# A change to a kernel

A Trainium2 kernel in raw Bass for eight cores. Each change is traced through the code before it is run; then its result is given, and at the end why.

## The inputs

From the reference program:

~~~python
kernel_name = 'mk_adj_resnorm_d1_adj_r2_9a4e15'
_drawn_inputs = setup_inputs
def setup_inputs(seed: int=0):
    np.random.seed(seed)
    _w = jnp.asarray
    def _rec_inputs():
        import jax
        import jax.numpy as jnp
        _gk = jax.random.key(seed)
        x = 7.22e-05 + 1 * jax.random.normal(jax.random.fold_in(_gk, 1), (128, 128, 512), jnp.float32)
        _a = jax.random.bernoulli(jax.random.fold_in(_gk, 2), 0.03125, (128, 128, 128))
        _a = jnp.logical_or(_a, jnp.eye(128, dtype=bool))
        adj = _a.astype(jnp.int32)
        return (x, adj)
    x, adj = _rec_inputs()
    def _L0_gnn_setup():
        import jax, jax.numpy as jnp
        import numpy as np
        import math
        D_MODEL = 512
        N_HEADS = 16
        D_HEAD = D_MODEL // N_HEADS
        B, S = (4, 1024)
        key = jax.random.key(seed)
        ks = jax.random.split(key, 10)
        x = jax.random.normal(ks[0], (B, S, D_MODEL), dtype=jnp.float32)
        mask = jax.random.randint(ks[1], (B, S, S), 0, 2, dtype=jnp.int32)
        eye = jnp.eye(S, dtype=jnp.int32)[None]
        mask = jnp.maximum(mask, eye)
        std = 1.0 / math.sqrt(D_MODEL)
        Wq = jax.random.normal(ks[2], (D_MODEL, D_MODEL), dtype=jnp.float32) * std
        Wk = jax.random.normal(ks[3], (D_MODEL, D_MODEL), dtype=jnp.float32) * std
        Wv = jax.random.normal(ks[4], (D_MODEL, D_MODEL), dtype=jnp.float32) * std
        Wo = jax.random.normal(ks[5], (D_MODEL, D_MODEL), dtype=jnp.float32) * std
        bq = jnp.zeros((D_MODEL,), dtype=jnp.float32)
        bk = jnp.zeros((D_MODEL,), dtype=jnp.float32)
        bv = jnp.zeros((D_MODEL,), dtype=jnp.float32)
        bo = jnp.zeros((D_MODEL,), dtype=jnp.float32)
        return {'x': x, 'mask': mask, 'Wq': Wq, 'bq': bq, 'Wk': Wk, 'bk': bk, 'Wv': Wv, 'bv': bv, 'Wo': Wo, 'bo': bo}
    _L0_gnn_all = _L0_gnn_setup()
    _L0_gnn_in = {k: v for k, v in _L0_gnn_all.items() if k in ('Wq', 'bq', 'Wk', 'bk', 'Wv', 'bv', 'Wo', 'bo')}
    del _L0_gnn_all
    return {'x': x, 'adj': adj, 'L0_gnn_Wq': _L0_gnn_in['Wq'], 'L0_gnn_bq': _L0_gnn_in['bq'], 'L0_gnn_Wk': _L0_gnn_in['Wk'], 'L0_gnn_bk': _L0_gnn_in['bk'], 'L0_gnn_Wv': _L0_gnn_in['Wv'], 'L0_gnn_bv': _L0_gnn_in['bv'], 'L0_gnn_Wo': _L0_gnn_in['Wo'], 'L0_gnn_bo': _L0_gnn_in['bo']}
def setup_inputs(seed=0):
    import zlib
    import numpy as np
    out = dict(_drawn_inputs(seed))
    spreads = {'L0_gnn_bq': (0.0, 0.1),
     'L0_gnn_bk': (0.0, 0.1),
     'L0_gnn_bv': (0.0, 0.1),
     'L0_gnn_bo': (0.0, 0.1)}
    factors = {}
    for name, (base, spread) in spreads.items():
        noise = np.random.default_rng([zlib.crc32(name.encode()), seed]).standard_normal(out[name].shape)
        drawn = base * np.exp(spread * noise) if base else spread * noise
        out[name] = jnp.asarray(drawn.astype(out[name].dtype))
    for name, factor in factors.items():
        out[name] = (out[name] * factor).astype(out[name].dtype)
    return out
~~~

## The kernel

This version passes the check below. Lines that stand in the diff are not repeated here, as marked.

~~~python
from contextlib import ExitStack
import concourse.bass as bass
import numpy as np
from concourse import mybir
ALU = mybir.AluOpType
ACT = mybir.ActivationFunctionType
F32 = mybir.dt.float32
F32R = mybir.dt.float32r
I32 = mybir.dt.int32
AX_X = mybir.AxisListType.X
NCORES = 8
P = 128
GB = 4
# ... lines 14 to 20 stand in the diff
    HC = H // KC
    TOK = GB * S
    NG = NB // GB
    SCALE = float(DH) ** -0.5
    assert S == P and KC == GB == HC == 4 and NB % GB == 0 and NG >= 2 and NG % 2 == 0
    NU = NG * KC
    K, Q, V, O = range(4)
    A, B = range(2)
    ROW_SLOTS = 6
    V_SLOTS = 7
# ... lines 31 to 37 stand in the diff
        def bank(name, shape):
            return ctx.enter_context(nc.psum_tensor(name, shape, F32))
        def sem(name):
            return ctx.enter_context(nc.semaphore(name))
# ... lines 42 to 47 stand in the diff
        q_all = sb("q_all", [P, 2, TOK])
        v = sb("v", [P, V_SLOTS, D])
        probs = [sb(f"probs{i}", [P, H, S]) for i in range(2)]
        probsT = sb("probsT", [P, H, S])
        oT_hi = sb("oT_hi", [P, OT_SLOTS, TOK], F32R)
        oT_lo = sb("oT_lo", [P, OT_SLOTS, TOK], F32R)
        rows = sb("rows", [P, ROW_SLOTS, D])
# ... lines 55 to 64 stand in the diff
        inv_sum = sb("inv_sum", [P, 2, H])
        moments = sb("moments", [P, GB, 6])
        mean_var = sb("mean_var", [P, GB, 2])
        var_eps = sb("var_eps", [P, GB])
        rstd = sb("rstd", [P, GB])
        minus_half = sb("minus_half", [P, 1])
        eps = sb("eps", [P, 1])
        scores = bank("scores", [P, HC, GB * S])
        pT_bank = [bank(f"pT_bank{i}", [P, HC * S]) for i in range(2)]
        kq_bank = bank("kq_bank", [P, TOK])
# ... lines 75 to 88 stand in the diff
        q_done, q_ready = sem("q_done"), sem("q_ready")
        scores_done, masked, max_ready = sem("scores_done"), sem("masked"), sem("max_ready")
        exp_ready, inv_ready, probs_ready = sem("exp_ready"), sem("inv_ready"), sem("probs_ready")
        pT_done, pT_ready = sem("pT_done"), sem("pT_ready")
        mask_ready, v_done, v_ready = sem("mask_ready"), sem("v_done"), sem("v_ready")
        o_done, o_hi_ready, o_lo_ready = sem("o_done"), sem("o_hi_ready"), sem("o_lo_ready")
        y_done, bo_added, y_added = sem("y_done"), sem("bo_added"), sem("y_added")
# ... lines 96 to 105 stand in the diff
            return rows[:, c, :] if g == 1 else x_raw[:, c % 2, :]
        def v_batch(u, slot):
            r = u % KC
            if u < 2:
                b = 2 * u + slot
            elif r == 3:
                b = u + 2 + slot
            elif (r, slot) in ((0, A), (2, B)):
                b = u + 3 - r // 2
            else:
                return None
            return b if b < NB else None
        def o_batch(u, slot):
            r = u % KC
            if u >= KC and (r == 1 or (r, slot) in ((0, B), (2, A))):
                return u - 4 + (r == 2 or (r, slot) == (1, B))
            return None
        def o_batches(u):
            return [o_batch(u, slot) for slot in (A, B) if o_batch(u, slot) is not None]
        def o_bank(b, slot=None):
            if b < FINAL:
                return pT_bank[slot][:]
            return kq_bank[:] if b == FINAL else scores[:, b - FINAL - 1, :]
        def oT_cells(u):
            return oT_hi[:, u % OT_SLOTS, :], oT_lo[:, u % OT_SLOTS, :]
        def ot_bank(half):
            return scores[:, HC - 1, :] if half == 1 else oy_bank[:]
        def ot_cols(half):
            return slice(0, TOK) if half is None else slice(half * TOK // 2, (half + 1) * TOK // 2)
        def qk_bank(u, which):
            return oy_bank if (u, which) == (0, Q) else kq_bank
        def row_slot(b):
            return b % ROW_SLOTS
        def row_uses(b):
            return b // ROW_SLOTS + 1
        def row_cells(b):
            return rows[:, row_slot(b), :]
        def heads(i):
            return slice(HC * i, HC * (i + 1))
        def upto(eng, semaphore, count):
# ... lines 146 to 163 stand in the diff
            def load_adj(b):
# ... lines 165 to 208 stand in the diff
            load_x(2, 1)
            for u in range(3, NU):
                if u >= KC and u + 4 < NB:
                    load_adj(u + 4)
                for b in o_batches(u - 1):
                    store(b)
                for g, c in splits_x(u):
                    if c < 2:
                        load_x(g, c + 2)
                    elif g + 1 < NG:
                        load_x(g + 1, c - 2)
                if u + 1 < NB:
                    load_rows(u + 1)
            for b in range(FINAL, NB):
                store(b)
            for slot in range(ROW_SLOTS):
# ... lines 225 to 230 stand in the diff
                                        xT_hi[g % 2][:, c, :].bitcast(F32),
                                        ALU.subtract).then_inc(xT_lo_ready, 1)
            def mask(b):
                g, i = divmod(b, GB)
                pool.wait_ge(adj_loaded[i], 16 * (g + 1))
                upto(pool, masked, KC * KC * (g - 1))
                nc.gpsimd.tensor_scalar(mask_add[:, g % 2, i, :], adj_in[:, i, :], 0.0, MASKED,
                                        ALU.is_equal, ALU.mult).then_inc(mask_ready, 1)
            def add_bo(b):
                if b == 0:
                    pool.wait_ge(bo_loaded, 16)
                pool.wait_ge(rows_loaded[row_slot(b)], 16 * row_uses(b))
                nc.gpsimd.tensor_tensor(row_cells(b), row_cells(b), bo_all[:],
                                        ALU.add).then_inc(bo_added, 1)
            def inverse_deviation(b):
                cell = slice(b % GB, b % GB + 1)
                pool.wait_ge(mean_ready, b + 1)
                nc.gpsimd.tensor_tensor(var_eps[:, cell], mean_var[:, b % GB, 1:2], eps[:],
                                        ALU.add).then_inc(var_ready, 1)
                pool.wait_ge(var_ready, b + 1)
                nc.gpsimd.tensor_tensor(rstd[:, cell], var_eps[:, cell], minus_half[:],
                                        ALU.pow).then_inc(rstd_ready, 1)
            nc.gpsimd.memset(ident[:], 0.0).then_inc(cleared, 1)
            pool.wait_ge(cleared, 1)
            nc.gpsimd.affine_select(out=ident[:], in_=ident[:], compare_op=ALU.not_equal, fill=1.0, base=0,
                                    pattern=[[-1, P]], channel_multiplier=1).then_inc(ident_ready, 1)
            nc.gpsimd.memset(minus_half[:], -0.5).then_inc(cleared, 1)
            nc.gpsimd.memset(eps[:], EPS).then_inc(cleared, 1)
# ... lines 259 to 275 stand in the diff
                    add_bo(u + 1)
            for b in range(FINAL, NB):
                inverse_deviation(b)
        @block.scalar
# ... lines 280 to 287 stand in the diff
                nc.scalar.activation(xT_hi[g % 2][:, c, :], x_staged(g, c), ACT.Copy).then_inc(xT_hi_ready, 1)
            def k_out(u):
                c = u % KC
# ... lines 291 to 297 stand in the diff
                for h in range(HC * i, HC * (i + 1)):
                    last = nc.scalar.activation(probs[two][:, h, :], probs[two][:, h, :], ACT.Exp,
                                                bias=neg_max[:, two, h:h + 1],
                                                accum_out=exp_sum[:, two, h:h + 1])
                last.then_inc(exp_ready, 1)
            def probsT_out(u, i):
                act.wait_ge(pT_done, GB * u + i + 1)
                if u == 0:
                    act.wait_ge(xT_lo_first, KC)
                upto(act, o_done, u)
                nc.scalar.activation(probsT[:, heads(i), :].rearrange("p h q -> p (h q)"), pT_bank[i % 2][:],
                                     ACT.Copy).then_inc(pT_ready, 1)
            def oT_high(u, half=None):
# ... lines 311 to 357 stand in the diff
                exps(u, 1)
                oT_high(u - 1)
                exps(u, 2)
                exps(u, 3)
# ... lines 362 to 370 stand in the diff
            exps(LAST, 3)
            for i in range(GB):
                probsT_out(LAST, i)
            oT_high(LAST, 0)
            oT_high(LAST, 1)
        @block.vector
# ... lines 377 to 389 stand in the diff
                                        xT_hi[g % 2][:, c, :].bitcast(F32),
                                        ALU.subtract).then_inc(xT_lo_first, 1)
            def q_out(u):
# ... lines 393 to 400 stand in the diff
                    dve.wait_ge(mask_ready, GB * g + i + 1)
                dve.wait_ge(scores_done, u + 1)
                if (u, i) == (0, 0):
                    dve.wait_ge(w_lo_ready[K], 2)
                    dve.wait_ge(w_lo_ready[Q], 2)
                if (u, i) == (1, 0):
                    dve.wait_ge(w_lo_ready[V], KC)
                upto(dve, pT_done, GB * (u - 2) + i + 1)
                nc.vector.tensor_tensor(probs[u % 2][:, heads(i), :],
                                        scores[:, :, i * S:(i + 1) * S],
                                        mask_add[:, g % 2, i, :].unsqueeze(1).broadcast_to([P, HC, S]),
                                        ALU.add).then_inc(masked, 1)
            def maxima(u, i):
                two = u % 2
                dve.wait_ge(masked, GB * u + i + 1)
                nc.vector.tensor_reduce(neg_max[:, two, heads(i)], probs[two][:, heads(i), :], axis=AX_X,
                                        op=ALU.max, negate=True).then_inc(max_ready, 1)
            def masked_maxima(u, i):
                masked_scores(u, i)
                masked_scores(u, i + 1)
                maxima(u, i)
                maxima(u, i + 1)
            def normalise(u, i):
                two = u % 2
                dve.wait_ge(exp_ready, GB * u + i + 1)
                nc.vector.reciprocal(inv_sum[:, two, heads(i)], exp_sum[:, two, heads(i)]).then_inc(inv_ready, 1)
                dve.wait_ge(inv_ready, GB * u + i + 1)
                nc.vector.tensor_tensor(probs[two][:, heads(i), :], probs[two][:, heads(i), :],
                                        inv_sum[:, two, heads(i)].unsqueeze(2).broadcast_to([P, HC, S]),
                                        ALU.mult).then_inc(probs_ready, 1)
            def oT_low(u, half=None):
# ... lines 432 to 444 stand in the diff
                nc.vector.tensor_tensor(row_cells(b), o_bank(b, slot), row_cells(b),
                                        ALU.add).then_inc(y_added, 1)
            def moments_of(b):
                dve.wait_ge(y_added, b + 1)
                nc.vector.bn_stats(moments[:, b % GB, :], row_cells(b)).then_inc(moments_ready, 1)
            def mean_and_variance(b):
                dve.wait_ge(moments_ready, b + 1)
                nc.vector.bn_aggr(mean_var[:, b % GB, :], moments[:, b % GB, :]).then_inc(mean_ready, 1)
            def result(b):
                cell = b % GB
                dve.wait_ge(rstd_ready, b + 1)
                nc.vector.tensor_scalar(row_cells(b), row_cells(b), mean_var[:, cell, 0:1],
                                        rstd[:, cell:cell + 1], ALU.subtract, ALU.mult).then_inc(normed, 1)
            def evict(u, slot):
                if v_batch(u, slot) is not None:
                    v_out(v_batch(u, slot), slot)
# ... lines 461 to 504 stand in the diff
                    evict(u - 1, B)
                for b in o_batches(u - 1):
                    moments_of(b)
                    mean_and_variance(b)
                for b in o_batches(u - 1):
                    result(b)
                masked_maxima(u, 0)
                masked_maxima(u, 2)
                q_out(u + 1)
                oT_low(u - 1)
# ... lines 515 to 533 stand in the diff
                residual(b)
                moments_of(b)
                mean_and_variance(b)
                if b > FINAL:
                    result(b - 1)
            result(NB - 1)
        @block.tensor
        def _(pe):
            def three_passes(dst, left, right, ready=None, chunks=range(KC)):
                for c in chunks:
                    if ready is not None:
                        ready(c)
                    for a, b in ((0, 0), (0, 1), (1, 0)):
                        last = nc.tensor.matmul(dst, left[a](c), right[b](c), start=(c == 0 and a == b),
# ... lines 548 to 568 stand in the diff
                elif u > 1:
                    pe.wait_ge(q_ready, u)
                project(u, K, k_done)
            def q_of(u):
                if u > 0:
                    pe.wait_ge(k_ready, u + 1)
                project(u, Q, q_done)
            def v_of(b, u, slot):
                g, cols = b // GB, slice(b % GB * S, (b % GB + 1) * S)
                upto(pe, pT_ready, GB * (u - 1) + 3 + slot)
                def ready(c):
                    if b == 0:
                        pe.wait_ge(w_lo_ready[V], c + 1)
                    x_ready(g, c)
                three_passes(pT_bank[slot][:],
                             [lambda c: xT_hi[g % 2][:, c, cols], lambda c: xT_lo[g % 2][:, c, cols]],
                             [lambda c: w_hi[V][:, c, :], lambda c: w_lo[V][:, c, :]],
                             ready if b % GB == 0 else None).then_inc(v_done, 1)
            def scores_of(u):
                pe.wait_ge(k_ready, u + 1)
                pe.wait_ge(q_ready, u + 1)
                upto(pe, masked, GB * u)
                for i in range(GB):
                    cols = slice(i * S, (i + 1) * S)
                    for j in range(HC):
                        head = slice(DH * j, DH * (j + 1))
                        last = nc.tensor.matmul(scores[:, j, cols], q_all[head, u % 2, cols], k_all[head, u % 2, cols],
                                                start=True, stop=True, tile_position=(DH * j, 0))
                last.then_inc(scores_done, 1)
            def probs_transposed(u, i):
                pe.wait_ge(probs_ready, GB * u + i + 1)
                if i >= 2:
                    pe.wait_ge(pT_ready, GB * u + i - 1)
                elif v_batch(u, i) is not None:
                    pe.wait_ge(v_ready, v_batch(u, i) + 1)
                elif o_batch(u, i) is not None:
                    pe.wait_ge(y_added, o_batch(u, i) + 1)
                else:
                    upto(pe, pT_ready, GB * (u - 1) + 3 + i)
                for j in range(HC):
                    last = nc.tensor.transpose(pT_bank[i % 2][:, j * S:(j + 1) * S],
                                               probs[u % 2][:, HC * i + j, :], ident[:])
                last.then_inc(pT_done, 1)
            def attention_out(u, half=None):
                g, c = divmod(u, KC)
                pe.wait_ge(v_ready, GB * (g + 1))
                if u == 0:
                    pe.wait_ge(q_ready, 1)
                else:
                    pe.wait_ge(o_lo_ready, u)
                for i in range(GB) if half is None else (2 * half, 2 * half + 1):
                    pe.wait_ge(pT_ready, GB * u + i + 1)
                    for j in range(HC):
                        h = HC * c + j
                        last = nc.tensor.matmul(ot_bank(half)[DH * j:DH * (j + 1), i * S:(i + 1) * S],
                                                v[:, (GB * g + i) % V_SLOTS, DH * h:DH * (h + 1)],
                                                probsT[:, HC * i + j, :],
                                                start=True, stop=True, tile_position=(0, DH * j))
                last.then_inc(o_done, 1)
            def output_projection(b, slot=None, chunks=range(KC)):
                g, cols = b // GB, slice(b % GB * S, (b % GB + 1) * S)
                def ready(c):
                    if b == 0:
                        pe.wait_ge(w_lo_ready[O], c + 1)
                    pe.wait_ge(o_lo_ready, KC * g + c + 1 + (b >= NB - GB // 2 and c == KC - 1))
                last = three_passes(o_bank(b, slot),
                                    [lambda c: oT_cells(KC * g + c)[0][:, cols],
                                     lambda c: oT_cells(KC * g + c)[1][:, cols]],
                                    [lambda c: w_hi[O][:, c, :], lambda c: w_lo[O][:, c, :]],
                                    ready if b % GB == 0 or b >= FINAL else None, chunks)
                if KC - 1 in chunks:
                    last.then_inc(y_done, 1)
            def fill(u, slot):
                if v_batch(u, slot) is not None:
                    v_of(v_batch(u, slot), u, slot)
                if o_batch(u, slot) is not None:
                    upto(pe, pT_ready, GB * (u - 1) + 3 + slot)
                    output_projection(o_batch(u, slot), slot)
# ... lines 647 to 654 stand in the diff
            fill(0, A)
# ... lines 656 to 661 stand in the diff
                probs_transposed(u - 1, 2)
                probs_transposed(u - 1, 3)
                q_of(u + 1)
                if u > 1:
# ... lines 666 to 678 stand in the diff
                output_projection(b, None, (0, 1))
            for b in range(FINAL, NB):
                output_projection(b, None, (2,))
            for i in range(GB):
                probs_transposed(LAST, i)
            attention_out(LAST, 0)
            attention_out(LAST, 1)
            for b in range(FINAL, NB):
                output_projection(b, None, (3,))
def kernel(x, adj, L0_gnn_Wq, L0_gnn_bq, L0_gnn_Wk, L0_gnn_bk, L0_gnn_Wv, L0_gnn_bv, L0_gnn_Wo, L0_gnn_bo):
    import concourse.bacc as bacc
    from concourse.bass_utils import run_bass_kernel_spmd
    x, adj = np.asarray(x), np.asarray(adj)
    NB, S, D = x.shape
    per_core, KC = NB // NCORES, D // P
    def column_blocks(w):
        return np.asarray(w).reshape(KC, P, KC, P).transpose(2, 1, 0, 3).reshape(KC, P, D)
    def row_chunks(w):
        return np.asarray(w).reshape(KC, P, D)
    def columns(b):
        return np.asarray(b).reshape(KC, P).T
# ... lines 700 to 707 stand in the diff
        own = slice(core * per_core, (core + 1) * per_core)
        xT = x[own].reshape(per_core // GB, GB * S, KC, P).transpose(0, 2, 3, 1)
        arrays = {"xT": xT, "x": x[own], "adj": adj[own], **shared}
        maps.append({name: np.ascontiguousarray(a) for name, a in arrays.items()})
    nc = bacc.Bacc("TRN2", target_bir_lowering=False, num_devices=1)
    args = [nc.dram_tensor(name, a.shape, mybir.dt.from_np(a.dtype), kind="ExternalInput").ap()
            for name, a in maps[0].items()]
    args.append(nc.dram_tensor("result", (per_core, S, D), F32, kind="ExternalOutput").ap())
    gnn_attention(nc, *args)
    r = run_bass_kernel_spmd(nc, maps, core_ids=list(range(NCORES)))
    return np.concatenate([r.results[c]["result"] for c in range(NCORES)], axis=0)
~~~

## The check

Each version is built for the chip and then run in the instruction-level simulator with its race detector on. The run must end, and the outputs must be finite and agree with the reference within bounds. A version can fail by a data race, a semaphore race, a deadlock, NaN or inf, wrong values, a read of memory that it has not written, or a refusal by the build. The simulator fills memory that was never written with NaN and refuses most reads of bytes that still belong to an earlier tile.

## Change 1, to the kernel above

~~~diff
--- before.py
+++ after.py
@@ -14,7 +14,7 @@
 DH = 32
 MASKED = -3.0e38
 EPS = 1e-5
-def gnn_attention(nc, xT, x, adj, Wk, Wq, Wv, Wo, bk, bq, bv, bo, out):
+def gnn_attention(nc, xT, x, adj, Wk, Wq, Wv, Wo, bkqv, bo, out):
     NB, S, D = x.shape
     KC = D // P
     H = D // DH
@@ -31,7 +31,7 @@
     OT_SLOTS = 6
     LAST = NU - 1
     FINAL = NB - GB
-    WARM_UP = 7
+    WARM_UP = 10
     with ExitStack() as ctx:
         def sb(name, shape, dt=F32):
             return ctx.enter_context(nc.sbuf_tensor(name, shape, dt))
@@ -42,6 +42,7 @@
         w_hi = [sb(f"w{w}_hi", [P, KC, D], F32R) for w in "kqvo"]
         w_lo = [sb(f"w{w}_lo", [P, KC, D], F32R) for w in "kqvo"]
         x_raw = sb("x_raw", [P, 2, TOK])
+        w_raw = sb("w_raw", [P, D])
         xT_hi = [sb(f"xT_hi{i}", [P, KC, TOK], F32R) for i in range(2)]
         xT_lo = [sb(f"xT_lo{i}", [P, KC, TOK], F32R) for i in range(2)]
         k_all = sb("k_all", [P, 2, TOK])
@@ -55,10 +56,7 @@
         adj_in = sb("adj_in", [P, GB, S], I32)
         mask_add = sb("mask_add", [P, 2, GB, S])
         ident = sb("ident", [P, P])
-        bk_col = sb("bk_col", [P, KC])
-        bq_col = sb("bq_col", [P, KC])
-        bq_scaled = sb("bq_scaled", [P, KC])
-        bv_all = sb("bv_all", [P, D])
+        bias_cols = sb("bias_cols", [P, 3 * KC])
         bo_all = sb("bo_all", [P, D])
         neg_max = sb("neg_max", [P, 2, H])
         exp_sum = sb("exp_sum", [P, 2, H])
@@ -75,14 +73,13 @@
         oy_bank = bank("oy_bank", [P, TOK])
         x_loaded = [[sem(f"x{i}_loaded{c}") for c in range(KC)] for i in range(2)]
         w_loaded = [[sem(f"w{w}_loaded{i}") for i in range(KC)] for w in "kqvo"]
-        bqk_loaded, bv_loaded, bo_loaded = sem("bqk_loaded"), sem("bv_loaded"), sem("bo_loaded")
+        biases_loaded, bo_loaded = sem("biases_loaded"), sem("bo_loaded")
         adj_loaded = [sem(f"adj_loaded{i}") for i in range(GB)]
         rows_loaded = [sem(f"rows_loaded{i}") for i in range(ROW_SLOTS)]
         rows_stored = [sem(f"rows_stored{i}") for i in range(ROW_SLOTS)]
         cleared, ident_ready = sem("cleared"), sem("ident_ready")
         w_hi_ready = [sem(f"w{w}_hi_ready") for w in "kqvo"]
         w_lo_ready = [sem(f"w{w}_lo_ready") for w in "kqvo"]
-        bq_ready = sem("bq_ready")
         xT_hi_ready = sem("xT_hi_ready")
         xT_lo_first, xT_lo_ready = sem("xT_lo_first"), sem("xT_lo_ready")
         k_done, k_ready = sem("k_done"), sem("k_ready")
@@ -96,10 +93,15 @@
         moments_ready, mean_ready = sem("moments_ready"), sem("mean_ready")
         var_ready, rstd_ready, normed = sem("var_ready"), sem("rstd_ready"), sem("normed")
         def w_staged(w, i):
-            if w == O or w < V and i >= 2:
-                return x_raw[:, i % 2 if w == O else w, :]
-            buf, cell = (probs[1], i) if w == V else (probs[0], 2 * i + w)
-            return buf[:, HC * cell:HC * (cell + 1), :].rearrange("p h k -> p (h k)")
+            if w == V:
+                return probs[1][:, HC * i:HC * (i + 1), :].rearrange("p h k -> p (h k)")
+            if w < V and i < 2:
+                return probs[0][:, HC * (2 * i + w):HC * (2 * i + w + 1), :].rearrange("p h k -> p (h k)")
+            if w < V:
+                return rows[:, GB, :] if (w, i) == (Q, 3) else v[:, GB + 2 * (i - 2) + w, :]
+            return (rows[:, GB + 1, :], x_raw[:, 0, :], x_raw[:, 1, :], w_raw[:])[i]
+        def bias(w, c):
+            return bias_cols[:, KC * w + c:KC * w + c + 1]
         def x_staged(g, c):
             if g == 0:
                 return probsT[:, HC * c:HC * (c + 1), :].rearrange("p h q -> p (h q)")
@@ -146,18 +148,18 @@
             if count > 0:
                 eng.wait_ge(semaphore, count)
         def splits_x(u):
-            r, g = u % KC, (u + 5) // KC
-            if not 2 <= g < NG or r not in (0, 3):
+            g, r = u // KC + 1, u % KC
+            if not 2 <= g < NG or r > 1:
                 return []
-            return [(g, c) for c in ((0, 1) if r == 3 else (2, 3))]
+            return [(g, 2 * r), (g, 2 * r + 1)]
         block = ctx.enter_context(nc.Block())
         @block.sync
         def _(sp):
             def load_x(g, c):
                 if g == 2 and c < 2:
-                    sp.wait_ge(w_lo_ready[O], c + 3)
+                    sp.wait_ge(w_lo_ready[O], c + 2)
                 elif g >= 2:
-                    sp.wait_ge(xT_lo_ready, KC * (g - 2) + c - 1)
+                    sp.wait_ge(xT_lo_ready, KC * (g - 1) + c - 1)
                 sp.dma_start(x_staged(g, c), xT[g, c]).then_inc(x_loaded[g % 2][c], 16)
             def load_weight(w, dram, i):
                 sp.dma_start(w_staged(w, i), dram[i]).then_inc(w_loaded[w][i], 16)
@@ -165,44 +167,38 @@
                 upto(sp, mask_ready, b - GB + 1)
                 sp.dma_start(adj_in[:, b % GB, :], adj[b]).then_inc(adj_loaded[b % GB], 16)
             def load_rows(b):
+                if b < GB:
+                    sp.wait_ge(xT_lo_ready, b + 1)
+                elif b < ROW_SLOTS:
+                    sp.wait_ge(*((w_lo_ready[Q], KC) if b == GB else (w_lo_ready[O], 1)))
                 upto(sp, rows_stored[row_slot(b)], 16 * (row_uses(b) - 1))
                 sp.dma_start(row_cells(b), x[b]).then_inc(rows_loaded[row_slot(b)], 16)
             def store(b):
                 sp.wait_ge(normed, b + 1)
                 sp.dma_start(out[b], row_cells(b)).then_inc(rows_stored[row_slot(b)], 16)
             load_weight(K, Wk, 0)
-            for c in range(KC):
+            load_x(0, 0)
+            load_weight(Q, Wq, 0)
+            for c in range(1, KC):
                 load_x(0, c)
-            load_weight(Q, Wq, 0)
-            sp.dma_start(bk_col[:], bk).then_inc(bqk_loaded, 16)
-            sp.dma_start(bq_col[:], bq).then_inc(bqk_loaded, 16)
             load_weight(K, Wk, 1)
             load_weight(Q, Wq, 1)
+            sp.dma_start(bias_cols[:], bkqv).then_inc(biases_loaded, 16)
             for b in range(GB):
                 load_adj(b)
             for i in range(KC):
                 load_weight(V, Wv, i)
-            sp.dma_start(bv_all[:], bv.partition_broadcast(P)).then_inc(bv_loaded, 16)
             load_weight(K, Wk, 2)
             load_weight(Q, Wq, 2)
             for c in range(KC):
                 load_x(1, c)
-            sp.wait_ge(w_lo_ready[K], 3)
             load_weight(K, Wk, 3)
-            sp.wait_ge(w_lo_ready[Q], 3)
             load_weight(Q, Wq, 3)
+            for i in range(KC):
+                load_weight(O, Wo, i)
             for b in range(GB, 2 * GB):
                 load_adj(b)
             sp.dma_start(bo_all[:], bo.partition_broadcast(P)).then_inc(bo_loaded, 16)
-            sp.wait_ge(w_lo_ready[K], 4)
-            load_weight(O, Wo, 0)
-            sp.wait_ge(w_lo_ready[Q], 4)
-            load_weight(O, Wo, 1)
-            sp.wait_ge(w_lo_ready[O], 1)
-            load_weight(O, Wo, 2)
-            sp.wait_ge(w_lo_ready[O], 2)
-            load_weight(O, Wo, 3)
-            sp.wait_ge(xT_lo_first, 2 * KC)
             for b in range(GB):
                 load_rows(b)
             load_x(2, 0)
@@ -225,6 +221,10 @@
                 sp.wait_ge(rows_stored[slot], 16 * len(range(slot, NB, ROW_SLOTS)))
         @block.gpsimd
         def _(pool):
+            def w_low(w, i):
+                pool.wait_ge(w_hi_ready[w], i + 1)
+                nc.gpsimd.tensor_tensor(w_lo[w][:, i, :], w_staged(w, i), w_hi[w][:, i, :].bitcast(F32),
+                                        ALU.subtract).then_inc(w_lo_ready[w], 1)
             def xT_low(g, c):
                 pool.wait_ge(xT_hi_ready, KC * g + c + 1)
                 nc.gpsimd.tensor_tensor(xT_lo[g % 2][:, c, :], x_staged(g, c),
@@ -259,17 +259,24 @@
             for b in range(GB):
                 mask(b)
             pool.wait_ge(cleared, 3)
-            for u in range(1, NU):
+            for c in range(KC):
+                xT_low(1, c)
+            w_low(K, 3)
+            mask(GB)
+            mask(GB + 1)
+            for u in range(2, NU):
                 for b in o_batches(u - 1):
                     inverse_deviation(b)
+                if u == 2:
+                    mask(GB + 2)
+                    mask(GB + 3)
+                    for i in range(KC):
+                        w_low(O, i)
+                if u == 3:
+                    for b in range(GB):
+                        add_bo(b)
                 if u >= KC and u + 4 < NB:
                     mask(u + 4)
-                elif u < KC:
-                    mask(u + 3)
-                if u == 3:
-                    mask(u + 4)
-                    for b in range(GB):
-                        add_bo(b)
                 for g, c in splits_x(u):
                     xT_low(g, c)
                 if 3 <= u < NU - 1:
@@ -280,8 +287,7 @@
         def _(act):
             def w_high(w, i):
                 act.wait_ge(w_loaded[w][i], 16)
-                nc.scalar.activation(w_hi[w][:, i, :], w_staged(w, i), ACT.Copy,
-                                     scale=SCALE if w == Q else 1.0).then_inc(w_hi_ready[w], 1)
+                nc.scalar.activation(w_hi[w][:, i, :], w_staged(w, i), ACT.Copy).then_inc(w_hi_ready[w], 1)
             def xT_high(g, c):
                 act.wait_ge(x_loaded[g % 2][c], 16 * (g // 2 + 1))
                 upto(act, q_done, KC * (g - 1))
@@ -291,7 +297,7 @@
                 act.wait_ge(k_done, u + 1)
                 upto(act, scores_done, u - 1)
                 nc.scalar.activation(k_all[:, u % 2, :], kq_bank[:],
-                                     ACT.Identity, bias=bk_col[:, c:c + 1]).then_inc(k_ready, 1)
+                                     ACT.Identity, bias=bias(K, c)).then_inc(k_ready, 1)
             def exps(u, i):
                 two = u % 2
                 act.wait_ge(max_ready, GB * u + i + 1)
@@ -311,47 +317,48 @@
                 cols = ot_cols(half)
                 act.wait_ge(o_done, u + 1 + (half or 0))
                 upto(act, y_done, GB * ((u - OT_SLOTS) // KC + 1))
-                nc.scalar.activation(oT_cells(u)[0][:, cols], ot_bank(half)[:, cols],
-                                     ACT.Copy).then_inc(o_hi_ready, 1)
+                nc.scalar.activation(oT_cells(u)[0][:, cols], ot_bank(half)[:, cols], ACT.Identity,
+                                     bias=bias(V, u % KC)).then_inc(o_hi_ready, 1)
             w_high(K, 0)
-            for c in range(KC):
+            xT_high(0, 0)
+            w_high(Q, 0)
+            for c in range(1, KC):
                 xT_high(0, c)
-            w_high(Q, 0)
             w_high(K, 1)
-            act.wait_ge(bqk_loaded, 32)
+            w_high(Q, 1)
+            act.wait_ge(biases_loaded, 16)
             k_out(0)
-            w_high(Q, 1)
             w_high(V, 0)
             w_high(V, 1)
+            w_high(V, 2)
             k_out(1)
-            w_high(V, 2)
             w_high(V, 3)
             w_high(K, 2)
             w_high(Q, 2)
             exps(0, 0)
             exps(0, 1)
+            xT_high(1, 0)
             exps(0, 2)
+            xT_high(1, 1)
             exps(0, 3)
+            xT_high(1, 2)
+            xT_high(1, 3)
+            k_out(2)
+            for i in range(GB):
+                probsT_out(0, i)
             w_high(K, 3)
-            k_out(2)
-            xT_high(1, 0)
-            probsT_out(0, 0)
-            probsT_out(0, 1)
-            w_high(Q, 3)
-            probsT_out(0, 2)
-            probsT_out(0, 3)
             exps(1, 0)
             exps(1, 1)
-            xT_high(1, 1)
+            w_high(Q, 3)
             exps(1, 2)
             exps(1, 3)
-            xT_high(1, 2)
-            xT_high(1, 3)
+            k_out(3)
             oT_high(0)
             for u in range(2, LAST):
                 for g, c in splits_x(u):
                     xT_high(g, c)
-                k_out(u + 1)
+                if u > 2:
+                    k_out(u + 1)
                 for i in range(GB):
                     probsT_out(u - 1, i)
                 exps(u, 0)
@@ -362,9 +369,11 @@
                 if u == 2:
                     for i in range(KC):
                         w_high(O, i)
-            for i in range(GB):
-                probsT_out(LAST - 1, i)
+            probsT_out(LAST - 1, 0)
+            probsT_out(LAST - 1, 1)
             exps(LAST, 0)
+            probsT_out(LAST - 1, 2)
+            probsT_out(LAST - 1, 3)
             exps(LAST, 1)
             oT_high(LAST - 1)
             exps(LAST, 2)
@@ -377,13 +386,8 @@
         def _(dve):
             def w_low(w, i):
                 dve.wait_ge(w_hi_ready[w], i + 1)
-                if w == Q:
-                    nc.vector.scalar_tensor_tensor(w_lo[w][:, i, :], w_staged(w, i), SCALE,
-                                                   w_hi[w][:, i, :].bitcast(F32), ALU.mult,
-                                                   ALU.subtract).then_inc(w_lo_ready[w], 1)
-                else:
-                    nc.vector.tensor_tensor(w_lo[w][:, i, :], w_staged(w, i), w_hi[w][:, i, :].bitcast(F32),
-                                            ALU.subtract).then_inc(w_lo_ready[w], 1)
+                nc.vector.tensor_tensor(w_lo[w][:, i, :], w_staged(w, i), w_hi[w][:, i, :].bitcast(F32),
+                                        ALU.subtract).then_inc(w_lo_ready[w], 1)
             def xT_low(g, c):
                 dve.wait_ge(xT_hi_ready, KC * g + c + 1)
                 nc.vector.tensor_tensor(xT_lo[g % 2][:, c, :], x_staged(g, c),
@@ -393,8 +397,8 @@
                 c = u % KC
                 dve.wait_ge(q_done, u + 1)
                 upto(dve, scores_done, u - 1)
-                nc.vector.tensor_scalar(q_all[:, u % 2, :], qk_bank(u, Q)[:], bq_scaled[:, c:c + 1], None,
-                                        ALU.add).then_inc(q_ready, 1)
+                nc.vector.tensor_scalar(q_all[:, u % 2, :], qk_bank(u, Q)[:], bias(Q, c), SCALE,
+                                        ALU.add, ALU.mult).then_inc(q_ready, 1)
             def masked_scores(u, i):
                 g = u // KC
                 if u % KC == 0:
@@ -432,13 +436,17 @@
                 cols = ot_cols(half)
                 dve.wait_ge(o_hi_ready, u + 1 + (half or 0))
                 hi, lo = oT_cells(u)
-                nc.vector.tensor_tensor(lo[:, cols], ot_bank(half)[:, cols], hi[:, cols].bitcast(F32),
-                                        ALU.subtract).then_inc(o_lo_ready, 1)
+                nc.vector.scalar_tensor_tensor(lo[:, cols], ot_bank(half)[:, cols], bias(V, u % KC),
+                                               hi[:, cols].bitcast(F32), ALU.add,
+                                               ALU.subtract).then_inc(o_lo_ready, 1)
             def v_out(b, slot):
                 dve.wait_ge(v_done, b + 1)
                 upto(dve, o_done, KC * ((b - V_SLOTS) // GB + 1))
-                nc.vector.tensor_tensor(v[:, b % V_SLOTS, :], pT_bank[slot][:], bv_all[:],
-                                        ALU.add).then_inc(v_ready, 1)
+                if b in (GB, GB + 2):
+                    dve.wait_ge(w_lo_ready[K], 3 + (b - GB) // 2)
+                if b == GB + 1:
+                    dve.wait_ge(w_lo_ready[Q], 3)
+                nc.vector.tensor_copy(v[:, b % V_SLOTS, :], pT_bank[slot][:]).then_inc(v_ready, 1)
             def residual(b, slot=None):
                 dve.wait_ge(y_done, b + 1)
                 dve.wait_ge(bo_added, b + 1)
@@ -461,44 +469,37 @@
                 if o_batch(u, slot) is not None:
                     residual(o_batch(u, slot), slot)
             w_low(K, 0)
-            for c in range(KC):
+            xT_low(0, 0)
+            w_low(Q, 0)
+            for c in range(1, KC):
                 xT_low(0, c)
-            w_low(Q, 0)
             w_low(K, 1)
-            dve.wait_ge(bqk_loaded, 32)
-            nc.vector.tensor_scalar(bq_scaled[:], bq_col[:], SCALE, None, ALU.mult).then_inc(bq_ready, 1)
             w_low(Q, 1)
-            dve.wait_ge(bq_ready, 1)
+            dve.wait_ge(biases_loaded, 16)
             q_out(0)
             for i in range(KC):
                 w_low(V, i)
-            w_low(K, 2)
-            w_low(Q, 2)
             masked_maxima(0, 0)
             masked_maxima(0, 2)
+            w_low(K, 2)
             q_out(1)
-            dve.wait_ge(bv_loaded, 16)
+            normalise(0, 0)
             evict(0, A)
-            normalise(0, 0)
             normalise(0, 1)
+            w_low(Q, 2)
             normalise(0, 2)
+            evict(0, B)
             normalise(0, 3)
-            evict(0, B)
-            w_low(K, 3)
-            xT_low(1, 0)
-            w_low(Q, 3)
             masked_maxima(1, 0)
             masked_maxima(1, 2)
             q_out(2)
-            xT_low(1, 1)
             normalise(1, 0)
             evict(1, A)
             normalise(1, 1)
+            w_low(Q, 3)
             normalise(1, 2)
             evict(1, B)
             normalise(1, 3)
-            xT_low(1, 2)
-            xT_low(1, 3)
             oT_low(0)
             for u in range(2, LAST):
                 if u > 2:
@@ -515,19 +516,21 @@
                 normalise(u, 0)
                 normalise(u, 1)
                 evict(u, A)
-                normalise(u, 2)
-                normalise(u, 3)
-                if u == 2:
-                    for i in range(KC):
-                        w_low(O, i)
+                if u < LAST - 1:
+                    normalise(u, 2)
+                    normalise(u, 3)
             masked_maxima(LAST, 0)
+            normalise(LAST - 1, 2)
+            normalise(LAST - 1, 3)
+            masked_maxima(LAST, 2)
+            oT_low(LAST - 1)
             moments_of(FINAL - 1)
             mean_and_variance(FINAL - 1)
-            masked_maxima(LAST, 2)
-            oT_low(LAST - 1)
+            normalise(LAST, 0)
+            normalise(LAST, 1)
             result(FINAL - 1)
-            for i in range(GB):
-                normalise(LAST, i)
+            normalise(LAST, 2)
+            normalise(LAST, 3)
             oT_low(LAST, 0)
             oT_low(LAST, 1)
             for b in range(FINAL, NB):
@@ -548,21 +551,23 @@
                                                 stop=(c == KC - 1 and a == 1))
                 return last
             def x_ready(g, c):
-                if g < 2:
-                    pe.wait_ge(xT_lo_first, KC * g + c + 1)
+                if g == 0:
+                    pe.wait_ge(xT_lo_first, c + 1)
                 else:
-                    pe.wait_ge(xT_lo_ready, KC * (g - 2) + c + 1)
-            def project(u, which, done):
+                    pe.wait_ge(xT_lo_ready, KC * (g - 1) + c + 1)
+            def project(u, which, done, chunks=range(KC)):
                 g, m = divmod(u, KC)
                 def ready(c):
                     if u < KC:
                         pe.wait_ge(w_lo_ready[which], m + 1)
                     x_ready(g, c)
-                three_passes(qk_bank(u, which)[:],
-                             [lambda c: w_hi[which][:, m, P * c:P * (c + 1)],
-                              lambda c: w_lo[which][:, m, P * c:P * (c + 1)]],
-                             [lambda c: xT_hi[g % 2][:, c, :], lambda c: xT_lo[g % 2][:, c, :]],
-                             ready if m == 0 or g == 0 else None).then_inc(done, 1)
+                last = three_passes(qk_bank(u, which)[:],
+                                    [lambda c: w_hi[which][:, m, P * c:P * (c + 1)],
+                                     lambda c: w_lo[which][:, m, P * c:P * (c + 1)]],
+                                    [lambda c: xT_hi[g % 2][:, c, :], lambda c: xT_lo[g % 2][:, c, :]],
+                                    ready if m == 0 or g == 0 else None, chunks)
+                if KC - 1 in chunks:
+                    last.then_inc(done, 1)
             def k_of(u):
                 if u == 1:
                     pe.wait_ge(k_ready, 1)
@@ -647,8 +652,9 @@
             pe.wait_ge(ident_ready, 1)
             for _ in range(WARM_UP):
                 nc.tensor.matmul(scores[:, 0, :P], ident[:], ident[:], start=True, stop=True)
-            k_of(0)
-            q_of(0)
+            for c in range(KC):
+                project(0, K, k_done, (c,))
+                project(0, Q, q_done, (c,))
             k_of(1)
             scores_of(0)
             q_of(1)
@@ -656,6 +662,8 @@
             fill(0, B)
             for u in range(1, LAST):
                 k_of(u + 1)
+                if u == 2:
+                    attention_out(0)
                 probs_transposed(u - 1, 0)
                 probs_transposed(u - 1, 1)
                 scores_of(u)
@@ -666,13 +674,13 @@
                     attention_out(u - 1)
                 fill(u, A)
                 fill(u, B)
-                if u == 1:
-                    attention_out(u - 1)
             scores_of(LAST)
+            probs_transposed(LAST - 1, 0)
+            probs_transposed(LAST - 1, 1)
             pe.wait_ge(q_ready, NU)
             output_projection(FINAL, None, (0, 1))
-            for i in range(GB):
-                probs_transposed(LAST - 1, i)
+            probs_transposed(LAST - 1, 2)
+            probs_transposed(LAST - 1, 3)
             attention_out(LAST - 1)
             pe.wait_ge(masked, GB * NU)
             for b in range(FINAL + 1, NB):
@@ -700,8 +708,8 @@
     shared = {
         "Wk": column_blocks(L0_gnn_Wk), "Wq": column_blocks(L0_gnn_Wq),
         "Wv": row_chunks(L0_gnn_Wv), "Wo": row_chunks(L0_gnn_Wo),
-        "bk": columns(L0_gnn_bk), "bq": columns(L0_gnn_bq),
-        "bv": np.asarray(L0_gnn_bv), "bo": np.asarray(L0_gnn_bo),
+        "bkqv": np.concatenate([columns(b) for b in (L0_gnn_bk, L0_gnn_bq, L0_gnn_bv)], axis=1),
+        "bo": np.asarray(L0_gnn_bo),
     }
     maps = []
     for core in range(NCORES):
~~~

### Trace

1. Hunks in diff order.
 - Signature takes `bkqv`; `WARM_UP` 7 to 10.
 - `w_raw` added (2048 B per partition); `bv_all` (2048 B) and three 16 B columns go; `bias_cols` (48 B) comes. `bq_ready`, `bv_loaded` and `bqk_loaded` go.
 - `w_staged` remapped onto `v` slots 4..6, `rows` 4 and 5, `x_raw` and `w_raw`. `splits_x`, `load_x` and `load_rows` waits are renumbered, and the SP order changes.
 - Pool takes `xT_low(1,c)`, `w_low(K,3)` and `w_low(O,i)`; its masks are rescheduled.
 - ACT: `w_high` unscaled, bias in `oT_high`, new order. DVE: `SCALE` in `q_out`, bias in `oT_low`, `v_out` a copy with new waits, new order and tail.
 - PE: interleaved K/Q projection at u=0, `attention_out(0)` moved to u=2, tail transposes moved. Host builds `bkqv`.

2. Constants: NB=16, NG=4, NU=16, LAST=15, FINAL=12. Net space change is 2048+48-2048-48 = 0 bytes.

3. Who owns the staging bytes? K2, Q2, K3 lie in `v` 4, 5, 6; Q3 in `rows` 4; O0 in `rows` 5; O1, O2 in `x_raw` 0, 1; O3 in `w_raw`. x group 1 is in `rows` 0..3. All these are first writes, so the SP loads need no wait.
 Overwrites: `v_out(4)` (u=2) waits `w_lo_ready[K]`>=3, b=5 waits Q>=3, b=6 waits K>=4. `load_rows(0..3)` wait `xT_lo_ready`>=b+1, `load_rows(4)` waits Q>=4, `load_rows(5)` waits O>=1. `load_x(2,0)` and `(2,1)` wait O>=2 and 3, the O1 and O2 readers. Each low pass waited on `w_hi_ready` or `xT_hi_ready`, so the ACT read is covered too.

4. Can `w_lo_ready[K]` be met by the wrong increment, since DVE adds K0..K2 and Pool adds K3? PE's `k_of(2)` waits for 3. Pool's K3 needs `w_high(K,3)`, which ACT issues after `k_out(2)`, which waits `k_done`>=3, which `k_of(2)` gives after its wait for 3. K3 therefore cannot precede K2. Q is all DVE and O all Pool. `xT_lo_first` is now group 0 only; `xT_lo_ready` is all Pool.

5. x groups. `splits_x`: u=4 gives (2,0),(2,1); u=5 (2,2),(2,3); u=8 (3,0),(3,1); u=9 (3,2),(3,3). SP loads (2,2),(2,3) at u=4, (3,0),(3,1) at u=5, (3,2),(3,3) at u=8. `load_x(2,2)` waits 4+2-1=5, the low pass of (2,0); `load_x(3,0)` waits 7, that of (2,2), the same `x_raw` half. Group 2 waits `q_done`>=4; PE issued `v_of(3)` at u=1 before `q_of(3)`. Group 3 waits 8; `v_of(7)` was at u=4. The Trainium skill's TensorE page has matmuls complete in program order, so the old xT reads are over. First users: `v_of(8)` at u=6 and `v_of(12)` at u=10, both behind `x_ready`.

6. Startup, does it deadlock? DVE's V3 low pass needs ACT past `k_out(1)`; that needs `k_of(1)`, which needs K>=2 and `k_ready`>=1, both earlier. `q_out(1)` needs `q_of(1)`, after `k_ready`>=2. `k_out(2)` needs `k_of(2)`, whose K2 and `q_ready`>=2 DVE gives before `normalise(0,0)`. The preceding `fill(0,A)` and `fill(0,B)` need only V and group 0. ACT's `xT_high(1,c)` waits only for loads. The transposes of unit 0 wait `v_ready`>=1 and 2; both evicts precede `masked_maxima(1,0)`. No cycle.

7. `k_out(3)` now runs before the loop. It needs `k_of(3)`: `q_ready`>=3 from `q_out(2)` and K>=4 from Pool, whose turn follows `xT_low(1,3)`. `attention_out(0)` follows `k_of(3)` and waits `v_ready`>=4, from `evict(1,B)`; that needs only `exps(1,2)` and `fill(1,B)`. Then `oT_high(0)` and `oT_low(0)` run, and `probsT_out(1,0)` waits `o_done`>=1. `if u > 2` skips the duplicate `k_out(3)`.

8. Pool and SP. Pool runs masks 0..3, xT group 1, K3, masks 4..5; at u=2 masks 6..7 and O. `load_adj(4..7)` needs only masks 0..3. `add_bo(0..3)` at u=3 matches `load_rows(0..3)`, and `load_rows(4)` at SP u=3 feeds `add_bo(4)`. At u=5 Pool does `inverse_deviation(0)` before waiting for row 6, which needs `store(0)`. Progress holds.

9. PE at u=0: K goes to `kq_bank`, Q to `oy_bank`, so the interleaved open groups use different banks. `start` occurs only at c=0, a=b=0. The done increment is attached only at chunk 3. The Trainium skill's PSUM page limits `first_mm` clearing to its own bank.

10. Tail. PE: `scores_of(15)`; transposes (14,0) after `y_added`>=12, (14,1) after `pT_ready`>=56; projection of batch 12 chunks 0,1 into `kq_bank` after `q_ready`>=16 and `o_lo_ready`>=13, 14; transposes (14,2),(14,3); `attention_out(14)`.
 DVE: `masked_maxima(15,0)` needs only `scores_done`>=16 and old `pT_done`. Then `normalise(14,2)` and `(14,3)` feed PE. ACT empties (14,0) and (14,1), so `pT_ready` 57 and 58 free the banks, then `exps(15,0)` has `max_ready` 61. `oT_low(14)` needs `exps(15,1)` and `attention_out(14)`, both supplied. Skipping (2),(3) in the loop at u=14 is matched exactly, and semaphore order is unchanged. Batches 13..15 wait `masked`>=64 before taking the scores banks. `result(11)` needs Pool's u=15 work, which needs `mean_ready` 12, issued earlier.

11. Arithmetic and operands. `(q + bq) * SCALE` equals the former scaled weight plus scaled bias. Rows of probs sum to one, so adding bv after attention is equal. The output partition 32j+d of unit c is feature 128c+32j+d, which is `columns(bv)[:, c]` = `bias_cols` column 8+c. hi is rounded(o+bv), lo is (o+bv)-hi. `scalar_tensor_tensor` has one PSUM tensor, one SBUF tensor and a pointer scalar, all from partition 0; the Trainium skill's PSUM page allows one PSUM tensor input. Both engines waited `biases_loaded`>=16 before any bias use. The host dict order (..., Wo, bkqv, bo) matches the signature, with shape [128,12].

12. No fault was found. The riskiest access is `v_out(6)` over K3's staging in `v` slot 6, read by Pool and ACT; `dve.wait_ge(w_lo_ready[K], 3 + (b - GB) // 2)`, which is 4 for b=6, closes it. The split increments of that semaphore are ordered by step 4. The forecast is a pass.

Verdict before the run: it passes the check (chance of passing: 88 in 100).

### Result

The version passed the check. It also gave the right result on a Trainium2 chip.

## Why change 1 passed

A near version deadlocked:

~~~text
DeadlockException: Deadlock detected!
simulate(): machine quiescent with 15 timeline(s) still parked — deadlock:
  Core 0: ACT waits for SP, SP waits for PL, PL waits for ACT.
  Core 0: ACT is stuck at I-522 (EventSemaphore, just before kernel.py:296): x0_loaded1 (Sem101) is 16 and must be >= 32. SP I-101 (DMACopy, kernel.py:163) would add 16, but SP is stuck at it.
  Core 0: SP is stuck at I-101 (DMACopy, kernel.py:163): wo_lo_ready (Sem151) is 2 and must be >= 3. PL I-233 (TensorTensor, kernel.py:226) would add 1, but PL is stuck at it; 1 more instruction would add to it.
[cut]
~~~

From that version to this one:

~~~diff
--- before.py
+++ after.py
@@ -149,8 +149,8 @@
                 eng.wait_ge(semaphore, count)
         def splits_x(u):
-            r, g = u % KC, (u + 5) // KC
-            if not 2 <= g < NG or r not in (0, 3):
+            g, r = u // KC + 1, u % KC
+            if not 2 <= g < NG or r > 1:
                 return []
-            return [(g, c) for c in ((0, 1) if r == 3 else (2, 3))]
+            return [(g, 2 * r), (g, 2 * r + 1)]
         block = ctx.enter_context(nc.Block())
         @block.sync
@@ -269,11 +269,9 @@
                     inverse_deviation(b)
                 if u == 2:
-                    w_low(O, 0)
-                    w_low(O, 1)
                     mask(GB + 2)
                     mask(GB + 3)
+                    for i in range(KC):
+                        w_low(O, i)
                 if u == 3:
-                    w_low(O, 2)
-                    w_low(O, 3)
                     for b in range(GB):
                         add_bo(b)
@@ -369,7 +367,7 @@
                 exps(u, 2)
                 exps(u, 3)
-                if u < KC:
-                    w_high(O, 2 * u - 4)
-                    w_high(O, 2 * u - 3)
+                if u == 2:
+                    for i in range(KC):
+                        w_high(O, i)
             probsT_out(LAST - 1, 0)
             probsT_out(LAST - 1, 1)
~~~

The easiest place to break is the loop through the output weights. `load_x(2, 1)` reuses the half of `x_raw` that held O2, so SP waits `w_lo_ready[O]` >= 3. Pool's `w_low(O, 2)` makes that count, and it first needs ACT's `w_high(O, 2)`. ACT must therefore issue that instruction before it blocks on x group 2.

In the passing version ACT issues all four `w_high(O, i)` at the end of u=2. `g, r = u // KC + 1, u % KC` puts the first `xT_high(2, 0)` and `xT_high(2, 1)` at u=4. Pool issues all four `w_low(O, i)` at u=2, so the third count does not depend on group 2.

In the near version `(u + 5) // KC` puts `(2, 0)` and `(2, 1)` at the top of u=3, while `w_high(O, 2 * u - 4)` gives O2 only at the end of u=3. The message shows the cycle. ACT needs `x0_loaded1` at 32 and has 16, SP needs `wo_lo_ready` at 3 and has 2, and Pool waits for ACT. O0 and O1 made the 2.

The rule comes from the code: an engine must not wait, earlier in its own stream, for something that its later instruction enables. The later split and the earlier weights each break this cycle on paper; neither alone was run.

The trace in hindsight. Steps 3, 5 and 8 supply the pieces: the O >= 2 and 3 waits, group 2 first split at u=4, and Pool's O work at u=2. No step sets ACT's `w_high(O, i)` against its `xT_high(2, c)`, the order that the near version broke. Step 6 closes "No cycle" for startup only, and step 8's "Progress holds" never names this loop. The pass supports the slot reuse that step 12 called riskiest, and the tail order of step 10. The chip's right result is a separate finding from the simulator's pass.

To carry over. When a staging buffer is reused and its load waits for a later pass over the old contents, check on each engine that the instructions feeding that pass come before the first wait for the new load.
